# A change to a kernel

A Trainium2 kernel in raw Bass. Each change is traced through the code before it is run; then its result is given, and at the end why.

## The inputs

The reference program's inputs, by name, type and shape:

~~~text
L0_attn_x: float32 [8, 256, 128]
L0_attn_Wqa: float32 [128, 64]
L0_attn_Wqb: float32 [64, 128]
L0_attn_Wkva: float32 [128, 32]
L0_attn_Wkvb: float32 [32, 64]
L0_attn_Wout: float32 [128, 128]
L0_attn_bout: float32 [128]
L0_ffn_wqkv: float32 [2, 128, 1536]
L0_ffn_q_scale: float32 [2, 64]
L0_ffn_k_scale: float32 [2, 64]
L0_ffn_wo: float32 [2, 512, 128]
L0_ffn_ln_g: float32 [2, 128]
L0_ffn_ln_b: float32 [2, 128]
L0_ffn_w1: float32 [2, 128, 682]
L0_ffn_b1: float32 [2, 682]
L0_ffn_w2: float32 [2, 341, 128]
L0_ffn_b2: float32 [2, 128]
~~~

## The kernel

This version passes the check below. Parts that the changes do not touch are left out, as marked.

~~~python
import numpy as np
import concourse.bass as bass
from concourse import mybir
from contextlib import ExitStack
FP32 = mybir.dt.float32
BF16 = mybir.dt.bfloat16
ALU = mybir.AluOpType
ACT = mybir.ActivationFunctionType
AX = mybir.AxisListType
PARTS = 128
BATCH, SEQ, DIM = 8, 256, 128
TILES = SEQ // PARTS
# ... lines 13 to 18 left out
SPLIT = 3
A_STACK = SPLIT * SPLIT * A_D
A_COLS = PARTS // A_GROUP
DEPTH, HEADS, HD = 2, 8, 64
WINDOW = 64
INNER = HEADS * HD
# ... lines 25 to 27 left out
HCH = [(c, min(PARTS, HID - c)) for c in range(0, HID, PARTS)]
NCH = len(HCH)
GROUPS = BATCH // 2
GT = 2 * TILES
# ... lines 32 to 42 left out
def shape_constants():
# ... lines 44 to 65 left out
    scale = base[None, :] ** ((t - f(SEQ // 2)) / f(WINDOW // 2))[:, None]
    for n, (lo, hi) in enumerate(((cos, cos), (-sin, sin))):
        tab = np.concatenate([lo, hi], 1)
        both = np.stack([tab * np.tile(scale, 2), tab / np.tile(scale, 2)], 1).astype(f)
# ... lines 70 to 72 left out
ONE = 1
# ... lines 74 to 84 left out
def build_program(nc, a, out):
    ctx = ExitStack()
    with ctx:
# ... lines 88 to 103 left out
        minus_half = sb("minus_half", [PARTS, 16])
        x_all = sb("x_all", [PARTS, BATCH, TILES, DIM])
        xT = sb("xT", [PARTS, BATCH, SEQ])
# ... lines 107 to 151 left out
        hT = sb("hT", [PARTS, SEQ])
        sq = sb("sq", [PARTS, 2, INNER])
# ... lines 154 to 159 left out
        v_b = [sb(f"v_b{i}", [PARTS, TILES, INNER]) for i in range(2)]
# ... lines 161 to 172 left out
        ln_g = sb("ln_g", [PARTS, 1])
        ln_b = sb("ln_b", [PARTS, 1])
        hTf = sb("hTf", [PARTS, 2, SEQ])
        stf = sb("stf", [PARTS, GT, 6])
        mvf = sb("mvf", [PARTS, GT, 2])
        vef = sb("vef", [PARTS, GT])
        rsf = sb("rsf", [PARTS, GT])
        yf = sb("yf", [PARTS, GT, DIM])
        yfT = sb("yfT", [PARTS, GT * PARTS])
# ... lines 182 to 189 left out
        bank = [pb(f"bank{i}", [PARTS, 1024]) for i in range(4)]
# ... lines 191 to 194 left out
        def S(name):
            if name not in names:
                names[name] = sem(name)
            return names[name]
        block = ctx.enter_context(nc.Block())
        def plain(eng):
            eng.sem_inc(S("plain"), 1)
# ... lines 202 to 210 left out
        USES_B = [(0, (0, 2, 4, 6)), (0, (1, 3, 5, 7)), (1, (0, 2)), (1, (1, 3)), (1, (4, 6)), (1, (5, 7))]
        NUB = len(USES_B)
        sc_b = [full(2), full(3), full(4)]
        pj = bank[0]
# ... lines 215 to 222 left out
        lnf = [full(0), full(1)]
# ... lines 224 to 226 left out
        def _(e):
# ... lines 228 to 237 left out
            def load_layer(l, first=False):
# ... lines 239 to 244 left out
                e.dma_start(scales[:, 0, :], a["L0_ffn_q_scale"][one, :].broadcast_to([PARTS, HD])).then_inc(ld_att, 16)
                e.dma_start(scales[:, 1, :], a["L0_ffn_k_scale"][one, :].broadcast_to([PARTS, HD])).then_inc(ld_att, 16)
                if not first:
                    e.wait_ge(S("f_x"), ONE + l * GROUPS)
# ... lines 249 to 258 left out
                e.dma_start(ln_g[:, :], a["L0_ffn_ln_g"][one, :].rearrange("o p -> p o")).then_inc(ld_ffn, 16)
                e.dma_start(ln_b[:, :], a["L0_ffn_ln_b"][one, :].rearrange("o p -> p o")).then_inc(ld_ffn, 16)
# ... lines 261 to 270 left out
            with e.Fori(0, GROUPS) as g:
                e.wait_ge(S("last_done"), g + 1)
                e.dma_start(out[bass.ds(g * 2, 2), :, :].rearrange("b (t p) d -> p (b t) d", p=PARTS),
                            xl[:, bass.ds(g, 1), :, :].rearrange("p o t d -> p (o t) d")).then_inc(st_out, 16)
            e.wait_ge(st_out, 16 * GROUPS)
        FFN_LOADS = 1 + 3 * NCH + 3
        @block.tensor
        def _(t):
# ... lines 279 to 301 left out
            def a_stack_t(b, k):
# ... lines 303 to 308 left out
                dst = full(6 + k % 2).bitcast(BF16)
# ... lines 310 to 313 left out
            def a_scores_q(b, par, u, prev=False):
# ... lines 315 to 325 left out
                dst = full(u % 2)
# ... lines 327 to 333 left out
            def a_turn_m(b):
                t.wait_ge(S("a_mp"), ONE + b + 1)
                plain(t)
                dst = full(0).bitcast(BF16)
# ... lines 338 to 341 left out
            def a_scores_k(b, par, u):
# ... lines 343 to 350 left out
                dst = full(2 + u % 2)
# ... lines 352 to 355 left out
            def a_values(b, par, g):
                t.wait_ge(S("a_exp"), ONE + b * NK + 3 * g + 3)
                if g == 0:
                    t.wait_ge(S("a_v"), ONE + b + 1)
                    t.wait_ge(S("a_yin"), ONE + b)
                dst = full(4 + g // 2)[:, (g % 2) * SEQ:(g % 2 + 1) * SEQ]
                for kt in range(TILES):
                    for i in range(A_GROUP):
                        h = g * A_GROUP + i
                        src = pT_k0[:, h, :] if kt == 0 else pT_k1[:, h, :]
# ... lines 366 to 392 left out
            def a_step(b, par, prev, one, two):
                nxt = 1 - par
                if two:
                    a_norm_t(b + 2)
                for u in range(NK):
# ... lines 398 to 404 left out
                    if two and u in (9, 10):
                        a_stack_t(b + 2, u - 9)
                if two:
# ... lines 408 to 411 left out
                if two:
# ... lines 413 to 415 left out
                if two:
                    a_stack_t(b + 2, 4)
                a_turn_back(b)
                if two:
# ... lines 420 to 433 left out
                a_stack_t(1, k)
            a_step(0, 0, False, True, True)
            with t.Fori(0, (BATCH - 4) // 2) as j:
                a_step(2 * j + 1, 1, True, True, True)
                a_step(2 * j + 2, 0, True, True, True)
            a_step(BATCH - 3, 1, True, True, True)
# ... lines 440 to 459 stand in the diff
                t.wait_ge(S("b_qkr"), ONE + 2 * i + n + 1)
                for c in range(2):
                    if n == 0:
                        t.wait_ge(S("b_v"), ONE + 2 * i + c + 1)
                    else:
                        t.wait_ge(S("b_trT_out"), ONE + 4 * i + c + 1)
                    for p in range(PAIRS):
                        m = t.transpose(pj[:, c * 512 + p * PARTS:c * 512 + (p + 1) * PARTS],
                                        rc[:, n, c, p * PARTS:(p + 1) * PARTS], ident)
                    m.then_inc(S("b_trT"), 1)
            def b_scores(x, par, u):
                qt, heads = USES_B[u]
                nk = keys_b(qt)
                if u == 0:
                    t.wait_ge(S("b_trT_out"), ONE + 4 * x + 4)
                t.wait_ge(S("b_exp"), ONE + x * NUB + (u - 2 if u >= 2 else 0))
                dst = sc_b[u % 3]
                mask = mask_b0[:, :, :] if qt == 0 else mask_b1[:, :, :]
                k0, k1 = (0, PARTS) if qt == 0 else (WINDOW, SEQ)
                t.matmul(dst[:, 0:len(heads) * nk], ident_h[:, :], mask.rearrange("p a b -> p (a b)"),
                         start=True, stop=False, skip_group_check=True)
                for n, h in enumerate(heads):
                    r = (h % 2) * HD
                    m = t.matmul(dst[:, n * nk:(n + 1) * nk],
                                 qkT[par][r:r + HD, 0, h // 2, qt * PARTS:(qt + 1) * PARTS],
                                 qkT[par][r:r + HD, 1, h // 2, k0:k1], start=False, stop=True,
                                 skip_group_check=True)
                m.then_inc(S("b_sc"), 1)
            def b_turn_p(i, par, h):
                t.wait_ge(S("b_p"), ONE + i * HEADS + h + 1)
                t.wait_ge(S("b_pT_act" if h % 2 == 0 else "b_pT_dve"), ONE + i * (HEADS // 2) + h // 2)
                dst = pt_b[h % 2]
                t.transpose(dst[:, 0:PARTS], p_b0[par][:, h, :], ident)
                for kb in range(2):
                    m = t.transpose(dst[:, (kb + 1) * PARTS:(kb + 2) * PARTS],
                                    p_b1[par][:, h, kb * PARTS:(kb + 1) * PARTS], ident)
                m.then_inc(S("b_pT"), 1)
            def b_values(i, par, p):
                t.wait_ge(S("b_pT_act"), ONE + i * (HEADS // 2) + p + 1)
                t.wait_ge(S("b_pT_dve"), ONE + i * (HEADS // 2) + p + 1)
                if p == 0:
                    t.wait_ge(S("b_x"), ONE + i)
                if p == 2:
                    t.wait_ge(S("b_o"), ONE + 2 * i + 1)
                for kb in range(2):
                    q0 = kb * PARTS
                    for k in range(2):
                        h = 2 * p + k
                        src = pT_b[:, h % 4, 0:SEQ] if kb == 0 else pT_b[:, h % 4, SEQ:SEQ + PARTS]
                        m = t.matmul(ov_b[k * HD:(k + 1) * HD, (p % 2) * SEQ + q0:(p % 2) * SEQ + SEQ],
                                     v_b[par][:, kb, h * HD:(h + 1) * HD], src, start=(kb == 0), stop=(kb == 1),
                                     skip_group_check=True)
                m.then_inc(S("b_pv"), 1)
            def b_out(i):
                t.wait_ge(S("b_o"), ONE + 2 * i + 2)
# ... lines 515 to 526 stand in the diff
                if one:
                    b_turn_qk(i + 1, 0)
                b_values(i, par, 1)
                b_turn_p(i, par, 4)
# ... lines 531 to 536 stand in the diff
                if one:
                    b_scores(i + 1, nxt, 0)
# ... lines 539 to 558 stand in the diff
                m.then_inc(S("f_h"), 1)
            def f_back_t(i):
                t.wait_ge(S("f_y"), ONE + i + 1)
                t.wait_ge(S("f_yT"), ONE + i)
                for n in range(GT):
                    m = t.transpose(lnf[1][:, n * PARTS:(n + 1) * PARTS], yf[:, n, :], ident)
                m.then_inc(S("f_ty"), 1)
            def f_up(i, c):
                if c == 0:
                    t.wait_ge(S("f_yT"), ONE + i + 1)
                h0, n = HCH[c]
                use = i * NCH + c
                if c < 2:
                    t.wait_ge(S("f_act"), ONE + i * NCH)
                else:
                    t.wait_ge(S("f_act"), ONE + i * NCH + c - 1)
                for half in range(2):
                    col = (1 - half) * HID + h0
                    m = t.matmul(up[half][c % 2][0:n, :], w1[:, col:col + n], yfT[:, :], start=True, stop=True)
                    m.then_inc(S("f_up"), 1)
            def f_down(i, c):
                h0, n = HCH[c]
                t.wait_ge(S("f_act"), ONE + i * NCH + c + 1)
                if c == 0:
                    t.wait_ge(S("f_x"), ONE + i)
                m = t.matmul(down[:, :], w2[0:n, c, :], act[0:n, c, :], start=(c == 0), stop=(c == NCH - 1))
# ... lines 585 to 624 stand in the diff
            t.wait_ge(S("f_x"), ONE + DEPTH * GROUPS)
            for g in range(GROUPS):
                for n in range(GT):
                    m = t.transpose(full(g)[:, n * PARTS:(n + 1) * PARTS],
                                    xT[:, 2 * g + n // TILES, (n % TILES) * PARTS:(n % TILES + 1) * PARTS], ident)
                m.then_inc(S("last_t"), 1)
# ... lines 631 to 637 stand in the diff
            s.activation(wkvaT[:, :], full(0)[0:A_KVL, PARTS:2 * PARTS], ACT.Copy).then_inc(S("w_copied"), 1)
            s.wait_ge(S("w_prod"), 1)
            s.activation(w_a[:, 0:DIM], full(1)[:, 0:DIM], ACT.Copy).then_inc(S("w_ready"), 1)
            s.activation(w_a[:, DIM:A_W].rearrange("p (c x) -> p c x", c=2),
                         full(1)[:, DIM:A_W].rearrange("p (x c) -> p c x", c=2), ACT.Copy).then_inc(S("w_ready"), 1)
            def a_xnT(b):
                s.wait_ge(S("a_xnT"), ONE + b + 1)
                s.wait_ge(S("a_qkv"), ONE + b)
                s.activation(xnT[:, :], full(7)[:, 0:SEQ], ACT.Copy).then_inc(S("a_xnT_out"), 1)
            def a_stack(b, n):
# ... lines 648 to 650 left out
                s.activation(stack[:, n, 0:A_HEADS, :, :, :].rearrange("p h i j d -> p (h i) j d"),
                             parts[:, n, 0:A_HEADS, :, :].rearrange("p h i d -> p (h i) d").unsqueeze(2)
                             .broadcast_to([PARTS, rows, SPLIT, A_D]), ACT.Copy)
                s.activation(stack[:, n, A_HEADS:A_QK, :, :, :].rearrange("p h i j d -> p h i (j d)"),
                             parts[:, n, A_HEADS:A_QK, :, :].rearrange("p h j d -> p h (j d)").unsqueeze(2)
                             .broadcast_to([PARTS, A_KV, SPLIT, SPLIT * A_D]), ACT.Copy)\
                    .then_inc(S("a_stack"), 1)
            def a_stack_out(b, par, k, first=False):
                n, h0, hs = STACKS[k]
                s.wait_ge(S("a_st"), ONE + b * NS + k + 1)
                if not first:
                    s.wait_ge(S("a_p2"), ONE + (b - 2) * NK + (NK // 2 if h0 == 0 else NK))
                src = full(6 + k % 2).bitcast(BF16)[0:A_STACK, 0:hs * PARTS].rearrange("p (h q) -> p h q", h=hs)
                s.activation(qkT_a[par][0:A_STACK, h0:h0 + hs, n * PARTS:(n + 1) * PARTS], src, ACT.Copy)\
                    .then_inc(S("a_st_out"), 1)
            def a_mT_out(b, first=False):
                s.wait_ge(S("a_mT"), ONE + b + 1)
                if not first:
                    s.wait_ge(ld_m, b * M_LOADS)
                s.activation(mT[:, :], full(0).bitcast(BF16)[0:SPLIT * A_HEADS, 0:SEQ], ACT.Copy)\
                    .then_inc(S("a_mT_out"), 1)
            def a_exp(b, u):
# ... lines 673 to 676 left out
                dst = pT_k0[:, h0:h0 + nh, :] if kt == 0 else pT_k1[:, h0:h0 + nh, :]
# ... lines 678 to 684 left out
            def a_oT(b):
                s.wait_ge(S("a_oT"), ONE + b + 1)
                s.wait_ge(S("a_y"), ONE + b)
                s.activation(oT_a[:, :], full(4)[:, 0:SEQ], ACT.Copy).then_inc(S("a_oT_out"), 1)
# ... lines 689 to 692 left out
            def a_step(b, par, prev, one, two):
# ... lines 694 to 703 left out
                if two:
# ... lines 705 to 708 left out
                if two:
# ... lines 710 to 712 left out
                if two:
# ... lines 714 to 720 left out
            for k in range(NS):
                a_stack_out(0, 0, k, first=True)
# ... lines 723 to 725 left out
            a_mT_out(0, first=True)
            for k in range(NS):
                a_stack_out(1, 1, k, first=True)
            a_step(0, 0, False, True, True)
            with s.Fori(0, (BATCH - 4) // 2) as j:
# ... lines 731 to 733 left out
            a_step(BATCH - 2, 0, True, True, False)
            a_step(BATCH - 1, 1, True, False, False)
            a_h0T(BATCH - 1)
            def b_hT(i, b):
                s.wait_ge(S("b_vp"), ONE + 2 * i)
# ... lines 739 to 754 stand in the diff
                    if n == 0 and c == 0:
                        s.wait_ge(S("b_sc"), ONE + done(x, NUB, first))
                    s.activation(qkT[par][:, c, :, n * PARTS:(n + 1) * PARTS],
                                 pj[:, c * 512:(c + 1) * 512].rearrange("p (a q) -> p a q", a=PAIRS),
                                 ACT.Copy).then_inc(S("b_trT_out"), 1)
            def b_exp(x, par, u, first=False):
                qt, heads = USES_B[u]
                s.wait_ge(S("b_sc"), ONE + x * NUB + u + 1)
                s.wait_ge(S("b_nm"), ONE + x * NUB + u + 1)
                if u == 0:
                    s.wait_ge(S("b_pT"), ONE + done(x, HEADS, first))
                nk = keys_b(qt)
                for n, h in enumerate(heads):
                    m = s.activation(p_slice_b(par, qt, h), sc_b[u % 3][:, n * nk:(n + 1) * nk], ACT.Exp,
                                     bias=nm_b[par][:, qt, h:h + 1], scale=r_q8[par][:, qt, h:h + 1],
                                     accum_out=sum_b[par][:, qt, h:h + 1])
                m.then_inc(S("b_exp"), 1)
            def b_pT_out(i, h):
                s.wait_ge(S("b_pT"), ONE + i * HEADS + h + 1)
                if h >= 4:
                    s.wait_ge(S("b_pv"), ONE + i * PAIRS + h // 2 - 1)
                s.activation(pT_b[:, h % 4, :], pt_b[h % 2][:, 0:PARTS + SEQ], ACT.Copy).then_inc(S("b_pT_act"), 1)
            def b_o(i, k):
                s.wait_ge(S("b_pv"), ONE + i * PAIRS + 2 * k + 2)
                s.wait_ge(S("b_y"), ONE + i)
                s.activation(oT_b[:, 2 * k:2 * k + 2, :], ov_b[:, :].rearrange("p (a q) -> p a q", a=2), ACT.Copy)\
                    .then_inc(S("b_o"), 1)
            def b_step(i, b, par, one, two):
                nxt = 1 - par
                b_pT_out(i, 0)
                if one:
                    b_v(i + 1, nxt)
                b_pT_out(i, 2)
                if one:
                    b_qkT(i + 1, nxt, 0)
                b_pT_out(i, 4)
                b_o(i, 0)
                if one:
                    b_qkT(i + 1, nxt, 1)
                b_pT_out(i, 6)
                if two:
                    b_hT(i + 2, b + 2)
                    b_sq(i + 2, 0)
                if one:
                    b_exp(i + 1, nxt, 0)
# ... lines 800 to 869 stand in the diff
            for par in range(2):
                m = v.memset(p_b1[par][:, :, 0:WINDOW], 0.0)
            m.then_inc(S("b_zero"), 1)
            v.memset(hTf[64:128, :, 0:1], 0.0).then_inc(S("f_zero"), 1)
            for par in range(2):
# ... lines 875 to 890 left out
            def a_stats(k, b0, b1):
# ... lines 892 to 902 left out
                v.tensor_scalar(ve[:, b0:b1, :], mv[:, b0:b1, :, 1], EPS, None, ALU.add).then_inc(S("a_ve"), 1)
            def a_norm(b):
                one = bass.ds(b, 1)
# ... lines 906 to 910 left out
            def a_rope(b):
                v.wait_ge(S("a_qkv"), ONE + b + 1)
                v.wait_ge(S("a_v"), ONE + b)
# ... lines 914 to 921 left out
            def a_split(b):
# ... lines 923 to 926 left out
                for i in range(SPLIT - 1):
                    own_x.step(v.tensor_copy(parts[:, :, :, i, :], rest[:, :, :, :]))
                    last = i == SPLIT - 2
# ... lines 930 to 962 left out
            def a_stats_of(b, k, src):
# ... lines 964 to 970 left out
                v.tensor_scalar(ve2[:, :], mv2[:, :, 1], EPS, None, ALU.add).then_inc(S("a_ve2"), 1)
# ... lines 972 to 979 left out
            def a_x1(b):
                v.wait_ge(S("a_rs2"), ONE + 2 * b + 1)
# ... lines 982 to 990 left out
            def a_h0(b):
                v.wait_ge(S("a_rs2"), ONE + 2 * b + 2)
# ... lines 993 to 1037 left out
            with v.Fori(1, BATCH - 2) as b:
# ... lines 1039 to 1044 left out
            def l_tables(l):
                v.wait_ge(ld_att, l * 64 + 64)
                v.wait_ge(S("b_rot"), ONE + l * (BATCH * TILES))
                for n in range(TILES):
                    v.tensor_tensor(tab_c[:, n, :, :], rot_raw[:, 0, n, :, :], scales[:, :, :], ALU.mult)
                    for k in range(2):
                        o = slice(k * (HD // 2), (k + 1) * (HD // 2))
                        p = slice((1 - k) * (HD // 2), (2 - k) * (HD // 2))
                        m = v.tensor_tensor(tab_s[:, n, :, o], rot_raw[:, 1, n, :, o], scales[:, :, p], ALU.mult)
                m.then_inc(S("b_tab"), 1)
                v.wait_ge(S("b_tab"), ONE + l + 1)
            def b_norms(i, n):
                v.wait_ge(S("b_sq"), ONE + 2 * i + n + 1)
                v.wait_ge(S("b_r"), ONE + 2 * i)
                v.tensor_reduce(ss[:, n, :], sq[:, :, :].rearrange("p c (h d) -> p (c h) d", d=HD), AX.X, ALU.add)\
# ... lines 1060 to 1070 stand in the diff
                for k in range(2):
                    o = slice(k * (HD // 2), (k + 1) * (HD // 2))
                    p = slice((1 - k) * (HD // 2), (2 - k) * (HD // 2))
                    m = v.tensor_tensor(dst[:, :, :, o], src[:, :, :, p],
                                        tab_s[:, n, :, o].unsqueeze(2).broadcast_to([PARTS, 2, HEADS, HD // 2]), ALU.mult)
                m.then_inc(S("b_rot"), 1)
            def b_r8(x, par, first=False):
                v.wait_ge(S("b_r"), ONE + 2 * x + 2)
                v.wait_ge(S("b_exp"), ONE + done(x, NUB, first))
                v.tensor_scalar(r_q8[par][:, :, :], r_qk[:, :, 0:HEADS], QK_SCALE, None, ALU.mult)\
                    .then_inc(S("b_r8"), 1)
            def b_max(x, par, u):
                qt, heads = USES_B[u]
                nk = keys_b(qt)
                v.wait_ge(S("b_sc"), ONE + x * NUB + u + 1)
                hs = slice(heads[0], heads[-1] + 1, 2)
                v.tensor_reduce(mx_b[par][:, qt, hs],
                                sc_b[u % 3][:, 0:len(heads) * nk].rearrange("p (h k) -> p h k", k=nk),
                                AX.X, ALU.max).then_inc(S("b_mx"), 1)
                v.wait_ge(S("b_mx"), ONE + x * NUB + u + 1)
                v.scalar_tensor_tensor(out=nm_b[par][:, qt, hs], in0=mx_b[par][:, qt, hs], scalar=-1.0,
                                       in1=r_q8[par][:, qt, hs], op0=ALU.mult, op1=ALU.mult).then_inc(S("b_nm"), 1)
            def b_probs(i, par, k):
                v.wait_ge(S("b_exp"), ONE + i * NUB + (4 if k == 0 else 6))
# ... lines 1095 to 1097 left out
                for h in range(h0, h0 + 4):
                    for qt in range(2):
                        m = v.tensor_scalar(p_slice_b(par, qt, h), p_slice_b(par, qt, h),
                                            inv_b[par][:, qt, h:h + 1], None, ALU.mult)
                    m.then_inc(S("b_p"), 1)
            def b_pT_out(i, h):
                v.wait_ge(S("b_pT"), ONE + i * HEADS + h + 1)
                if h >= 4:
                    v.wait_ge(S("b_pv"), ONE + i * PAIRS + h // 2 - 1)
                v.tensor_copy(pT_b[:, h % 4, :], pt_b[h % 2][:, 0:PARTS + SEQ]).then_inc(S("b_pT_dve"), 1)
            def b_x(i, b):
# ... lines 1109 to 1144 stand in the diff
                    m = v.bn_stats(stf[:, n, :], lnf[0][:, n * PARTS:(n + 1) * PARTS])
                m.then_inc(S("f_st"), 1)
                v.wait_ge(S("f_st"), ONE + i + 1)
                plain(v)
                for n in range(GT):
                    m = v.bn_aggr(mvf[:, n, :], stf[:, n, :])
                m.then_inc(S("f_mv"), 1)
                v.wait_ge(S("f_mv"), ONE + i + 1)
                v.tensor_scalar(vef[:, :], mvf[:, :, 1], EPS, None, ALU.add).then_inc(S("f_ve"), 1)
            def f_norm(i):
                v.wait_ge(S("f_rs"), ONE + i + 1)
                v.wait_ge(S("f_ty"), ONE + i)
                for n in range(GT):
# ... lines 1158 to 1163 stand in the diff
                v.wait_ge(S("f_gate"), ONE + i * NCH + c + 1)
                v.wait_ge(S("f_down"), ONE + i)
                v.scalar_tensor_tensor(out=act[0:n, c, :], in0=up[1][c % 2][0:n, :], scalar=b1[0:n, 0, c:c + 1],
                                       in1=gate[0:n, c, :], op0=ALU.add, op1=ALU.mult).then_inc(S("f_act"), 1)
            def f_x(i, g):
                v.wait_ge(S("f_down"), ONE + i + 1)
                x = xT[:, bass.ds(g * 2, 2), :].rearrange("p o s -> p (o s)")
# ... lines 1171 to 1205 stand in the diff
            for g in range(GROUPS):
                v.wait_ge(S("last_t"), g + 1)
                for n in range(GT):
                    m = v.bn_stats(stl[:, g, n, :], full(g)[:, n * PARTS:(n + 1) * PARTS])
            m.then_inc(S("last_st"), 1)
            v.wait_ge(S("last_st"), 1)
            for g in range(GROUPS):
                for n in range(GT):
# ... lines 1214 to 1216 left out
            v.tensor_scalar(vel[:, :], mvl[:, :, :, 1].rearrange("p g t -> p (g t)"), EPS, None, ALU.add)\
                .then_inc(S("last_ve"), 1)
            v.wait_ge(S("last_rs"), 1)
            for g in range(GROUPS):
                for n in range(GT):
                    m = v.tensor_scalar(xl[:, g, n, :], full(g)[:, n * PARTS:(n + 1) * PARTS], mvl[:, g, n, 0:1],
                                        rsl[:, g * GT + n:g * GT + n + 1], ALU.subtract, ALU.mult)
                m.then_inc(S("last_n"), 1)
                v.wait_ge(S("last_n"), g + 1)
                v.tensor_tensor(xl[:, g, :, :], xl[:, g, :, :],
                                x_all[:, 2 * g:2 * g + 2, :, :].rearrange("p b t d -> p (b t) d"), ALU.add)\
                    .then_inc(S("last_done"), 1)
        @block.gpsimd
        def _(g):
            for name in ("a_v a_rs2 b_r b_add b_qkr f_rs").split():
                g.sem_inc(S(name), ONE)
            g.wait_ge(S("half"), 1)
            def a_rs(k, b0, b1):
                g.wait_ge(S("a_ve"), k + 1)
                w = (b1 - b0) * TILES
                g.tensor_tensor(rs1[:, b0:b1, :].rearrange("p b t -> p (b t)"),
                                ve[:, b0:b1, :].rearrange("p b t -> p (b t)"), minus_half[:, 0:w], ALU.pow)\
                    .then_inc(S("a_rs"), 1)
            def a_v(b, par, first=False):
                g.wait_ge(S("a_rope"), ONE + b + 1)
                if not first:
                    g.wait_ge(S("a_pv"), ONE + (b - 1) * A_KV)
                plain(g)
                g.tensor_copy(v_a[par][:, :, :, 0:A_D], v_new[:, :, :].rearrange("p t (h d) -> p t h d", d=A_D))\
                    .then_inc(S("a_v"), 1)
            def a_rs2(b):
                for k in range(2):
                    g.wait_ge(S("a_ve2"), ONE + 2 * b + k + 1)
                    g.tensor_tensor(rs2[:, :], ve2[:, :], minus_half[:, 0:TILES], ALU.pow).then_inc(S("a_rs2"), 1)
            def a_step(b, par, prev, one):
                if one:
                    a_v(b + 1, 1 - par)
                if prev:
                    a_rs2(b - 1)
# ... lines 1256 to 1258 left out
            a_v(0, 0, first=True)
            a_step(0, 0, False, True)
            with g.Fori(0, (BATCH - 2) // 2) as j:
# ... lines 1262 to 1264 left out
            a_rs2(BATCH - 1)
            def b_norm(i, n):
                g.wait_ge(S("b_n2"), ONE + 2 * i + n + 1)
                g.wait_ge(S("b_r8"), ONE + i)
                g.tensor_tensor(r_qk[:, n, :], ss[:, n, :], minus_half[:, :], ALU.pow).then_inc(S("b_r"), 1)
                g.wait_ge(S("b_rot"), ONE + 2 * i + n + 1)
                g.tensor_tensor(rc[:, n, :, :], rc[:, n, :, :], rs[:, n, :, :], ALU.add).then_inc(S("b_add"), 1)
                g.wait_ge(S("b_add"), ONE + 2 * i + n + 1)
# ... lines 1273 to 1286 stand in the diff
        "L0_ffn_wqkv", "L0_ffn_q_scale", "L0_ffn_k_scale", "L0_ffn_wo", "L0_ffn_ln_g", "L0_ffn_ln_b", "L0_ffn_w1",
        "L0_ffn_b1", "L0_ffn_w2", "L0_ffn_b2"]
def kernel(**inputs):
    import numpy as _np
    import concourse.bacc as _bacc
    from concourse import mybir as _mybir
# ... lines 1293 to 1302 left out
    out = nc.dram_tensor("out_dram", (BATCH, SEQ, DIM), _mybir.dt.float32, kind="ExternalOutput").ap()
# ... lines 1304 to 1306 left out
~~~

## The check

Each version is built for the chip and then run in the instruction-level simulator with its race detector on. The run must end, and the outputs must be finite and agree with the reference within bounds. A version can fail by a data race, a semaphore race, a deadlock, NaN or inf, wrong values, a read of memory that it has not written, or a refusal by the build. The simulator fills memory that was never written with NaN and refuses most reads of bytes that still belong to an earlier tile.

## Change 1, to the kernel above

~~~diff
--- before.py
+++ after.py
@@ -440,20 +440,22 @@
             a_step(BATCH - 2, 0, True, True, False)
             a_step(BATCH - 1, 1, True, False, False)
             a_h0(BATCH - 1)
-            def b_proj(i, n):
+            def b_proj(i, n, dst=pj, fresh=False):
                 if n == 0:
                     t.wait_ge(S("b_hT"), ONE + 2 * i + 2)
+                if n == 0 and not fresh:
                     t.wait_ge(S("b_trT_out"), ONE + 4 * i)
-                else:
+                elif n == 1 and not fresh:
                     t.wait_ge(S("b_rot"), ONE + 2 * i + 1)
                 for c in range(2):
-                    m = t.matmul(pj[:, c * INNER:(c + 1) * INNER], hT[:, n * PARTS:(n + 1) * PARTS],
+                    m = t.matmul(dst[:, c * INNER:(c + 1) * INNER], hT[:, n * PARTS:(n + 1) * PARTS],
                                  wqkv[:, c * INNER:(c + 1) * INNER], start=True, stop=True)
                 m.then_inc(S("b_qk"), 1)
-            def b_v(i):
-                t.wait_ge(S("b_rot"), ONE + 2 * i + 2)
-                for n in range(TILES):
-                    m = t.matmul(pj[:, n * INNER:(n + 1) * INNER], hT[:, n * PARTS:(n + 1) * PARTS],
+            def b_v(i, dst=pj, fresh=False):
+                if not fresh:
+                    t.wait_ge(S("b_rot"), ONE + 2 * i + 2)
+                for n in range(TILES):
+                    m = t.matmul(dst[:, n * INNER:(n + 1) * INNER], hT[:, n * PARTS:(n + 1) * PARTS],
                                  wqkv[:, 2 * INNER:3 * INNER], start=True, stop=True)
                     m.then_inc(S("b_vp"), 1)
             def b_turn_qk(i, n):
@@ -515,12 +517,15 @@
                 for p in range(PAIRS):
                     m = t.matmul(ov_b[:, 0:SEQ], wo[:, p, :], oT_b[:, p, :], start=(p == 0), stop=(p == PAIRS - 1))
                 m.then_inc(S("b_y"), 1)
-            def b_step(i, par, one, two):
+            def b_step(i, par, one, two, group=None):
                 nxt = 1 - par
+                last = group is not None
                 if one:
                     b_v(i + 1)
                 b_turn_p(i, par, 0)
                 b_turn_p(i, par, 1)
+                if last:
+                    f_norm_t(group)
                 b_values(i, par, 0)
                 b_turn_p(i, par, 2)
                 b_turn_p(i, par, 3)
@@ -531,6 +536,8 @@
                 b_turn_p(i, par, 5)
                 if one:
                     b_turn_qk(i + 1, 1)
+                if last:
+                    f_back_t(group)
                 b_values(i, par, 2)
                 b_turn_p(i, par, 6)
                 b_turn_p(i, par, 7)
@@ -539,20 +546,19 @@
                 if two:
                     b_proj(i + 2, 0)
                 b_values(i, par, 3)
+                if last:
+                    f_up(group, 0)
                 if one:
                     b_scores(i + 1, nxt, 1)
-                if one:
                     b_scores(i + 1, nxt, 2)
+                if two:
+                    b_proj(i + 2, 1)
                 b_out(i)
                 if one:
-                    b_scores(i + 1, nxt, 3)
-                if two:
-                    b_proj(i + 2, 1)
-                if one:
-                    b_scores(i + 1, nxt, 4)
-                    b_scores(i + 1, nxt, 5)
+                    for u in range(3, NUB):
+                        b_scores(i + 1, nxt, u)
             def f_norm_t(i):
-                t.wait_ge(S("f_hT"), ONE + 4 * i + 4)
+                t.wait_ge(S("f_hT"), ONE + i + 1)
                 t.wait_ge(S("f_y"), ONE + i)
                 for n in range(GT):
                     m = t.transpose(lnf[0][:, n * PARTS:(n + 1) * PARTS], hTf[:, n // TILES, (n % TILES) * PARTS:(n % TILES + 1) * PARTS], ident)
@@ -585,40 +591,42 @@
                 if c == NCH - 1:
                     m.then_inc(S("f_down"), 1)
             def f_body(i, more):
-                f_up(i, 0)
                 f_up(i, 1)
                 if more:
                     f_norm_t(i + 1)
                 f_up(i, 2)
                 f_down(i, 0)
+                if more:
+                    f_back_t(i + 1)
                 f_down(i, 1)
                 f_down(i, 2)
                 if more:
-                    f_back_t(i + 1)
+                    f_up(i + 1, 0)
             with t.Fori(0, DEPTH) as l:
                 i0 = l * BATCH
+                g0 = l * GROUPS
                 t.wait_ge(ld_att, l * 64 + 64)
                 t.wait_ge(S("a_h0T_out"), ONE + BATCH)
-                t.wait_ge(S("f_x"), ONE + l * GROUPS)
-                b_proj(i0, 0)
-                b_proj(i0, 1)
-                b_v(i0)
+                t.wait_ge(S("f_x"), ONE + g0)
+                b_proj(i0, 0, bank[0], fresh=True)
+                b_proj(i0, 1, bank[1], fresh=True)
+                b_v(i0, bank[2], fresh=True)
+                b_proj(i0 + 1, 0, bank[3], fresh=True)
                 b_turn_qk(i0, 0)
                 b_turn_qk(i0, 1)
-                b_proj(i0 + 1, 0)
+                for u in range(3):
+                    b_scores(i0, 0, u)
                 b_proj(i0 + 1, 1)
-                for u in range(NUB):
+                for u in range(3, NUB):
                     b_scores(i0, 0, u)
                 with t.Fori(0, (BATCH - 2) // 2) as j:
                     b_step(i0 + 2 * j, 0, True, True)
                     b_step(i0 + 2 * j + 1, 1, True, True)
                 b_step(i0 + (BATCH - 2), 0, True, False)
-                b_step(i0 + (BATCH - 1), 1, False, False)
-                g0 = l * GROUPS
                 t.wait_ge(ld_ffn, (l + 1) * (16 * FFN_LOADS))
+                b_step(i0 + (BATCH - 1), 1, False, False, g0)
                 t.wait_ge(S("b_x"), ONE + i0 + BATCH)
-                f_norm_t(g0)
-                f_back_t(g0)
+                plain(t)
                 with t.Fori(0, GROUPS - 1) as g:
                     f_body(g0 + g, True)
                 f_body(g0 + (GROUPS - 1), False)
@@ -631,7 +639,7 @@
         @block.scalar
         def _(s):
             for name in ("a_xnT_out a_stack a_st_out a_mT_out a_exp a_ov a_oT_out a_h0T_out b_hT b_sq b_v b_trT_out b_exp b_pT_act b_o "
-                         "f_hT f_yT f_gate").split():
+                         "f_gate").split():
                 s.sem_inc(S(name), ONE)
             s.wait_ge(S("w_t"), 1)
             s.activation(wqaT[:, :], full(0)[0:A_QL, 0:PARTS], ACT.Copy).then_inc(S("w_copied"), 1)
@@ -739,16 +747,16 @@
                 src = xT[:, bass.ds(b, 1), :].rearrange("p o s -> p (o s)")
                 s.activation(hT[0:64, :], src[0:64, :], ACT.Copy).then_inc(S("b_hT"), 1)
                 s.activation(hT[64:128, 1:SEQ], src[64:128, 0:SEQ - 1], ACT.Copy).then_inc(S("b_hT"), 1)
-            def b_sq(i, n):
+            def b_sq(i, n, src=pj):
                 s.wait_ge(S("b_qk"), ONE + 2 * i + n + 1)
                 s.wait_ge(S("b_ss"), ONE + 2 * i + n)
-                s.activation(sq[:, :, :].rearrange("p c n -> p (c n)"), pj[:, :], ACT.Square).then_inc(S("b_sq"), 1)
-            def b_v(x, par, first=False):
+                s.activation(sq[:, :, :].rearrange("p c n -> p (c n)"), src[:, :], ACT.Square).then_inc(S("b_sq"), 1)
+            def b_v(x, par, src=pj, first=False):
                 for n in range(TILES):
                     s.wait_ge(S("b_vp"), ONE + 2 * x + n + 1)
                     if n == 0:
                         s.wait_ge(S("b_pv"), ONE + done(x, PAIRS, first))
-                    s.activation(v_b[par][:, n, :], pj[:, n * INNER:(n + 1) * INNER], ACT.Copy).then_inc(S("b_v"), 1)
+                    s.activation(v_b[par][:, n, :], src[:, n * INNER:(n + 1) * INNER], ACT.Copy).then_inc(S("b_v"), 1)
             def b_qkT(x, par, n, first=False):
                 for c in range(2):
                     s.wait_ge(S("b_trT"), ONE + 4 * x + 2 * n + c + 1)
@@ -800,70 +808,51 @@
                 b_o(i, 1)
                 if one:
                     b_exp(i + 1, nxt, 1)
+                if two:
+                    b_sq(i + 2, 1)
+                if one:
                     b_exp(i + 1, nxt, 2)
-                if two:
-                    b_sq(i + 2, 1)
-                if one:
                     b_exp(i + 1, nxt, 3)
                     b_exp(i + 1, nxt, 4)
                     b_exp(i + 1, nxt, 5)
-            def f_hT(i, g):
-                s.wait_ge(S("f_h"), ONE + i)
-                src = xT[:, bass.ds(g * 2, 2), :]
-                for n in range(2):
-                    s.activation(hTf[0:64, n, :], src[0:64, n, :], ACT.Copy).then_inc(S("f_hT"), 1)
-                    s.activation(hTf[64:128, n, 1:SEQ], src[64:128, n, 0:SEQ - 1], ACT.Copy).then_inc(S("f_hT"), 1)
-            def f_yT(i):
-                s.wait_ge(S("f_ty"), ONE + i + 1)
-                s.wait_ge(S("f_up"), ONE + i * (2 * NCH))
-                s.activation(yfT[:, :], lnf[1], ACT.Identity, bias=ln_b[:, 0:1], scale=ln_g[:, 0:1])\
-                    .then_inc(S("f_yT"), 1)
             def f_gate(i, c):
                 h0, n = HCH[c]
                 s.wait_ge(S("f_up"), ONE + i * (2 * NCH) + 2 * c + 1)
                 s.wait_ge(S("f_act"), ONE + i * NCH)
                 s.activation(gate[0:n, c, :], up[0][c % 2][0:n, :], ACT.Gelu, bias=b1[0:n, 1, c:c + 1])\
                     .then_inc(S("f_gate"), 1)
-            def f_body(i, g, more):
-                if more:
-                    f_hT(i + 1, g + 1)
+            def f_body(i):
                 for c in range(NCH):
                     f_gate(i, c)
-                if more:
-                    f_yT(i + 1)
             with s.Fori(0, DEPTH) as l:
                 i0 = l * BATCH
                 s.wait_ge(S("b_zero"), 2)
                 s.wait_ge(S("f_x"), ONE + l * GROUPS)
                 s.wait_ge(S("a_h0T_out"), ONE + BATCH)
                 b_hT(i0, 0)
-                b_sq(i0, 0)
-                b_sq(i0, 1)
-                b_v(i0, 0, first=True)
+                b_sq(i0, 0, bank[0])
+                b_sq(i0, 1, bank[1])
+                b_v(i0, 0, bank[2], first=True)
+                b_hT(i0 + 1, 1)
+                b_sq(i0 + 1, 0, bank[3])
                 b_qkT(i0, 0, 0, first=True)
                 b_qkT(i0, 0, 1, first=True)
-                b_hT(i0 + 1, 1)
-                b_sq(i0 + 1, 0)
+                b_exp(i0, 0, 0, first=True)
                 b_sq(i0 + 1, 1)
-                for u in range(NUB):
-                    b_exp(i0, 0, u, first=True)
+                for u in range(1, NUB):
+                    b_exp(i0, 0, u)
                 with s.Fori(0, (BATCH - 2) // 2) as j:
                     b_step(i0 + 2 * j, 2 * j, 0, True, True)
                     b_step(i0 + 2 * j + 1, 2 * j + 1, 1, True, True)
                 b_step(i0 + (BATCH - 2), BATCH - 2, 0, True, False)
                 b_step(i0 + (BATCH - 1), BATCH - 1, 1, False, False)
-                g0 = l * GROUPS
                 s.wait_ge(ld_ffn, (l + 1) * (16 * FFN_LOADS))
-                s.wait_ge(S("b_x"), ONE + i0 + BATCH)
-                f_hT(g0, 0)
-                f_yT(g0)
-                with s.Fori(0, GROUPS - 1) as g:
-                    f_body(g0 + g, g, True)
-                f_body(g0 + (GROUPS - 1), GROUPS - 1, False)
+                with s.Fori(0, GROUPS) as g:
+                    f_body(l * GROUPS + g)
         @block.vector
         def _(v):
             for name in ("a_xn a_rope a_parts a_mx a_mp a_inv a_o a_yin a_ve2 a_h0 b_tab b_ss b_n2 b_rot b_r8 b_scq b_mx b_nm b_inv "
-                         "b_p b_pT_dve b_x f_st f_mv f_ve f_y f_act f_x").split():
+                         "b_p b_pT_dve b_x f_st f_mv f_hT f_ve f_y f_yT f_act f_x").split():
                 v.sem_inc(S(name), ONE)
             v.memset(minus_half[:, :], -0.5).then_inc(S("half"), 1)
             v.memset(hT[64:128, 0:1], 0.0).then_inc(S("b_zero"), 1)
@@ -1060,11 +1049,11 @@
                     .then_inc(S("b_ss"), 1)
                 v.wait_ge(S("b_ss"), ONE + 2 * i + n + 1)
                 v.tensor_scalar(ss[:, n, :], ss[:, n, :], TINY, None, ALU.max).then_inc(S("b_n2"), 1)
-            def b_rot(i, n):
+            def b_rot(i, n, bank_qk=pj):
                 v.wait_ge(S("b_trT"), ONE + 4 * i)
                 v.wait_ge(S("b_qkr"), ONE + 2 * i)
                 v.wait_ge(S("b_sq"), ONE + 2 * i + n + 1)
-                src = pj[:, :].rearrange("p (c h d) -> p c h d", c=2, d=HD)
+                src = bank_qk[:, :].rearrange("p (c h d) -> p c h d", c=2, d=HD)
                 v.tensor_tensor(rc[:, n, :, :].rearrange("p c (h d) -> p c h d", d=HD), src,
                                 tab_c[:, n, :, :].unsqueeze(2).broadcast_to([PARTS, 2, HEADS, HD]), ALU.mult)
                 dst = rs[:, n, :, :].rearrange("p c (h d) -> p c h d", d=HD)
@@ -1109,36 +1098,47 @@
                 v.wait_ge(S("b_y"), ONE + i + 1)
                 x = xT[:, bass.ds(b, 1), :].rearrange("p o s -> p (o s)")
                 v.tensor_tensor(x, ov_b[:, 0:SEQ], x, ALU.add).then_inc(S("b_x"), 1)
-            def b_step(i, b, par, one, two):
+            def b_step(i, b, par, one, two, group=None):
                 nxt = 1 - par
+                last = group is not None
                 b_probs(i, par, 0)
+                if last:
+                    f_hT(group, 0)
+                b_pT_out(i, 1)
                 if one:
                     b_norms(i + 1, 1)
-                b_pT_out(i, 1)
                 b_probs(i, par, 1)
-                for h in (3, 5):
-                    b_pT_out(i, h)
+                b_pT_out(i, 3)
+                if last:
+                    f_stats(group)
+                b_pT_out(i, 5)
+                if last:
+                    f_norm(group)
                 if one:
                     b_r8(i + 1, nxt)
                 b_pT_out(i, 7)
+                if last:
+                    f_yT(group)
                 if one:
                     b_max(i + 1, nxt, 0)
                 if two:
                     b_rot(i + 2, 0)
                 if one:
                     b_max(i + 1, nxt, 1)
-                if one:
                     b_max(i + 1, nxt, 2)
+                if two:
+                    b_norms(i + 2, 0)
+                    b_rot(i + 2, 1)
                 b_x(i, b)
-                if two:
-                    b_norms(i + 2, 0)
-                if one:
-                    b_max(i + 1, nxt, 3)
-                if two:
-                    b_rot(i + 2, 1)
-                if one:
-                    b_max(i + 1, nxt, 4)
-                    b_max(i + 1, nxt, 5)
+                if one:
+                    for u in range(3, NUB):
+                        b_max(i + 1, nxt, u)
+            def f_hT(i, g):
+                v.wait_ge(S("f_h"), ONE + i)
+                plain(v)
+                src = xT[:, bass.ds(g * 2, 2), :]
+                v.tensor_copy(hTf[0:64, :, :], src[0:64, :, :])
+                v.tensor_copy(hTf[64:128, :, 1:SEQ], src[64:128, :, 0:SEQ - 1]).then_inc(S("f_hT"), 1)
             def f_stats(i):
                 v.wait_ge(S("f_h"), ONE + i + 1)
                 for n in range(GT):
@@ -1158,6 +1158,10 @@
                     m = v.tensor_scalar(yf[:, n, :], lnf[0][:, n * PARTS:(n + 1) * PARTS], mvf[:, n, 0:1],
                                         rsf[:, n:n + 1], ALU.subtract, ALU.mult)
                 m.then_inc(S("f_y"), 1)
+            def f_yT(i):
+                v.wait_ge(S("f_ty"), ONE + i + 1)
+                v.wait_ge(S("f_up"), ONE + i * (2 * NCH))
+                v.tensor_scalar(yfT[:, :], lnf[1], ln_g[:, 0:1], ln_b[:, 0:1], ALU.mult, ALU.add).then_inc(S("f_yT"), 1)
             def f_act(i, c):
                 h0, n = HCH[c]
                 v.wait_ge(S("f_up"), ONE + i * (2 * NCH) + 2 * c + 2)
@@ -1171,35 +1175,39 @@
                 v.scalar_tensor_tensor(out=x, in0=down[:, :], scalar=b2[:, 0:1], in1=x, op0=ALU.add, op1=ALU.add)\
                     .then_inc(S("f_x"), 1)
             def f_body(i, g, more):
+                if more:
+                    f_hT(i + 1, g + 1)
                 f_act(i, 0)
+                if more:
+                    f_stats(i + 1)
                 f_act(i, 1)
                 if more:
-                    f_stats(i + 1)
+                    f_norm(i + 1)
                 f_act(i, 2)
                 if more:
-                    f_norm(i + 1)
+                    f_yT(i + 1)
                 f_x(i, g)
             with v.Fori(0, DEPTH) as l:
                 i0 = l * BATCH
+                g0 = l * GROUPS
                 l_tables(l)
                 for n in range(TILES):
-                    b_rot(i0, n)
+                    b_rot(i0, n, bank[n])
                     b_norms(i0, n)
                 b_r8(i0, 0, first=True)
-                b_rot(i0 + 1, 0)
+                b_rot(i0 + 1, 0, bank[3])
                 b_norms(i0 + 1, 0)
+                for u in range(3):
+                    b_max(i0, 0, u)
                 b_rot(i0 + 1, 1)
-                for u in range(NUB):
+                for u in range(3, NUB):
                     b_max(i0, 0, u)
                 with v.Fori(0, (BATCH - 2) // 2) as j:
                     b_step(i0 + 2 * j, 2 * j, 0, True, True)
                     b_step(i0 + 2 * j + 1, 2 * j + 1, 1, True, True)
                 b_step(i0 + (BATCH - 2), BATCH - 2, 0, True, False)
-                b_step(i0 + (BATCH - 1), BATCH - 1, 1, False, False)
-                g0 = l * GROUPS
                 v.wait_ge(ld_ffn, (l + 1) * (16 * FFN_LOADS))
-                f_stats(g0)
-                f_norm(g0)
+                b_step(i0 + (BATCH - 1), BATCH - 1, 1, False, False, g0)
                 with v.Fori(0, GROUPS - 1) as g:
                     f_body(g0 + g, g, True)
                 f_body(g0 + (GROUPS - 1), GROUPS - 1, False)
@@ -1273,14 +1281,15 @@
                 k = rc[:, n, 1, :].rearrange("p (h d) -> p h d", d=HD)
                 g.tensor_tensor(k, k, r_qk[:, n, HEADS:2 * HEADS].unsqueeze(2).broadcast_to([PARTS, HEADS, HD]),
                                 ALU.mult).then_inc(S("b_qkr"), 1)
+            def f_rs(i):
+                g.wait_ge(S("f_ve"), ONE + i + 1)
+                g.tensor_tensor(rsf[:, :], vef[:, :], minus_half[:, 0:GT], ALU.pow).then_inc(S("f_rs"), 1)
             with g.Fori(0, DEPTH) as l:
                 with g.Fori(0, BATCH) as b:
                     for n in range(TILES):
                         b_norm(l * BATCH + b, n)
                 with g.Fori(0, GROUPS) as q:
-                    i = l * GROUPS + q
-                    g.wait_ge(S("f_ve"), ONE + i + 1)
-                    g.tensor_tensor(rsf[:, :], vef[:, :], minus_half[:, 0:GT], ALU.pow).then_inc(S("f_rs"), 1)
+                    f_rs(l * GROUPS + q)
             g.wait_ge(S("last_ve"), 1)
             g.tensor_tensor(rsl[:, :], vel[:, :], minus_half[:, :], ALU.pow).then_inc(S("last_rs"), 1)
 _INS = ["L0_attn_x", "L0_attn_Wqa", "L0_attn_Wqb", "L0_attn_Wkva", "L0_attn_Wkvb", "L0_attn_Wout", "L0_attn_bout",
~~~

### Trace

1. Hunks in order.
 - Tensor `b_proj`/`b_v`: gain `dst` and `fresh`; `fresh` drops the `b_trT_out`/`b_rot` waits.
 - Tensor `b_step`: gains `group`, places `f_norm_t`, `f_back_t`, `f_up(group, 0)`, and moves `b_proj(i + 2, 1)` ahead of `b_out`.
 - `f_norm_t`: waits `f_hT` at one per group instead of four.
 - Tensor `f_body` and layer loop: `f_up(i + 1, 0)` at the tail; the prologue spreads over `bank[0]` to `bank[3]`.
 - Scalar: `f_hT` and `f_yT` leave; `b_sq`/`b_v` take `src`; prologue and step reordered.
 - Vector: `f_hT`, `f_yT` arrive; `b_rot` takes a bank; steps reordered.
 - Gpsimd: `f_rs` is wrapped only.

2. Prologue banks. Each `bank[i]` is 1024 fp32, 4 KiB, so two PSUM banks; every matmul writes 512 columns, exactly one of them. Are all eight free at layer start? For l=1, `t.wait_ge(S("f_x"), ONE + g0)` demands four `f_x`; each follows `f_down`, which follows `f_act`, which follows `f_gate`, and `f_yT` precedes `f_x` on Vector. All FFN readers are finished. For l=0, `a_h0T_out >= ONE + BATCH` ends the attention chain; the attention bodies are partly left out, but that wait follows the last `a_h0` transposes, themselves fed by the last normalisations.

3. First trip, i0=0, counts above ONE. Tensor writes qk(0,0) to bank[0], qk(0,1) to bank[1], v(0) to bank[2]. Scalar `b_sq(0,0)` reads bank[0]; Vector `b_rot(0,0,bank[0])` waits `b_sq` 1; `b_norms` raises `b_ss` 1, releasing `b_sq(0,1)`. `b_v(0)` reads bank[2]. `b_hT(1,1)` waits `b_vp` 2, so hT is no longer read by batch 0. Tensor then fills bank[3] with qk(1,0). `b_sq(1,0,bank[3])` waits `b_qk` 3 and `b_ss` 2, both reachable. The names agree: writer and both readers use the same bank in each case.

4. Does `b_turn_qk(0,0)` overwrite bank[0] early? It waits `b_qkr` 1, which gpsimd raises after `b_rot` 1, and `b_rot` waited `b_sq`. Both readers are done. `b_turn_qk(0,1)` waits `b_trT_out` for the copied halves.

5. Scores at 2, 3 and 4 (`sc_b = [full(2), full(3), full(4)]`), which by size are bank[1] and half of bank[2]. `b_scores(0,0,0)` waits `b_trT_out` 4, which follows `b_qkr` 2 and hence both reads of bank[1]. Bank[2] is read by `b_v`, and `b_turn_qk(0, 0)` has waited `b_v` 1 and 2. No overlap remains.

6. `b_proj(1,1)` goes to pj after three scores, waiting only `b_rot` 3. pj then holds the transposes of batch 0; their readers are covered by the `b_trT_out` 4 wait made by score 0 on the same queue. Its turn needs `b_rot(1,0)`, which waits `b_trT` 4 and `b_sq` 3; neither depends on a later score. Vector does `b_max` 0 to 2, then `b_rot(1,1)`; Scalar does exp 0, then `b_sq(1,1)`, whose `b_ss` 3 comes from `b_norms(1,0)`, already earlier. Score 3 waits `b_exp` 1. No cycle. `b_exp(u>=1)` without `first` loses nothing, since only `if u == 0` uses it.

7. When does bank[3] pass to later tiles? The first `b_step` opens with `b_v(1)` waiting `b_rot` 4, so `b_rot(1,0,bank[3])` has completed before any `b_turn_p` or `b_values`.

8. Middle trip, i=3, two true. Tensor: score(4,0), proj(5,0), values 3, scores 1 and 2, proj(5,1), out, scores 3 to 5. proj(5,1) needs `b_rot(5,0)`, issued after `b_max(4,0)`. Scalar: `b_sq(5,0)`, exp 0, `b_o(3,1)`, exp 1, `b_sq(5,1)`. That last waits `b_ss` 11 from `b_norms(5,0)`, which follows `b_max(4,2)`; score 2 needs only exp counts already reached. `b_rot(5,1)` then waits `b_sq(5,1)`, and `b_x(3)` comes after; `b_out` needs `b_o`, which Scalar issued before exp 1. `b_norms(4,1)` now follows `b_pT_out(3,1)`, which needs only turn 1. It runs.

9. Last step, i=7, g0=0. Vector `f_hT(0,0)` reads xT of batches 0 and 1. Are those `b_x` writes complete, rather than merely issued earlier? `b_values(2..)` waits `b_x` and leads through `b_pv`, `b_o`, `b_y` to Vector waits, so yes. Group 3's batches 6 and 7 are read in trip g=2; Tensor's `b_x >= ONE + i0 + BATCH` precedes `f_up(g0, 1)`, which Vector awaited in `f_act`. Column 0 keeps the `f_zero` memset, an earlier Vector write. Only the second copy of `f_hT` increments; the Trainium skill's PSUM page states that Vector's queue is strict FIFO and that updates fire on completion, and the copies touch disjoint partitions.

10. Progress there: `f_norm_t` follows turn 1; `f_stats` waits `f_h`; `f_rs` needs gpsimd past `b_norm(7,1)`, released in step 6; `f_norm` then raises `f_y`; `f_back_t` precedes values 2; `f_yT` waits `f_ty` after `b_pT_out(7)`, whose turn 7 follows values 2, which needs only pT 5 and `b_o` 1. `f_up(0,0)` gets `f_yT` 1. `lnf` is full(0)/full(1), pj's space, idle after the `b_trT_out` wait of batch 7.

11. Does `f_up(0,0)` strike a live PSUM bank? It writes `up[0][0]` and `up[1][0]` before `b_x(7)`. Score banks are read out, because `b_probs` needs all six exps. The `pt_b` tiles are read out too: `b_values` p=3 waits four of both pT counts. Only `ov_b` is still live. The lines that lay out `up`, `down`, `pt_b` and `ov_b` are left out, so this stays open; `f_up(0,1)` and `f_down` remain behind the `b_x` wait.

12. FFN body, i=0. `f_norm_t(1)` waits `f_y` 1 (lnf[0] read) and `f_hT` 2. `f_hT(1)` waits `f_h` 1 before replacing hTf. `f_back_t(1)` waits `f_y` 2 and `f_yT` 1; `f_norm(1)` sits after `f_act` 1, whose `f_up` is already issued. `f_yT(1)` waits `f_up` 2*NCH, so yfT is unread. `f_up(1,0)` waits `f_act` NCH, freeing both parities. At the last trip `more` is false and group 3's `f_up(3,0)` was done by trip 2.

13. Removed Scalar `b_x` wait: remaining `f_gate` reads only `up`, `b1`, and has `f_up` and `ld_ffn`. `f_hT` and `f_yT` initial ONE moves to Vector, their only incrementer. `f_yT` on Vector computes `lnf[1]*ln_g + ln_b`: one PSUM tensor, fp32 pointer scalars, SBUF output, all legal; the values match the old ACTIVATE. The `ld_ffn` waits move up one step; the printed load waits name only `f_x`, so no cycle shows.

14. Weighing: no printed line yields a fault. The riskiest access is `f_up(group, 0)` into the attention banks; the pT waits of `b_values` close all but `ov_b`, whose placement is unseen. The prologue's four banks close by `f_x`, `b_trT_out` and `b_rot`. The forecast is a pass.

Verdict before the run: it passes the check (chance of passing: 79 in 100).

### Result

The version passed the check.

## Why change 1 passed

A near version failed with a data race:

~~~text
RaceCondition: Serialization hazard (Pool instruction with Q7 core 4 reading SBUF partitions 64-79 then Pool instruction with Q7 core 0 reading SBUF partitions 64-79): the earlier instruction is Pool instruction #79 and engine Pool is only synchronized with Pool instructions through #78 when the current instruction issues; two Q7 cores both reading, or both writing, the same 16 SBUF partitions at the same time can corrupt data and hang the Pool engine (seen on trn2 hardware). Make the Pool engine wait for the earlier instruction's completion before it issues the current one.
Earlier instruction:
[cut]
~~~

From that version to this one (the hunks that bear on the fault; 3 others are left out):

~~~diff
--- before.py
+++ after.py
@@ -1102,4 +1103,6 @@
                 last = group is not None
                 b_probs(i, par, 0)
+                if last:
+                    f_hT(group, 0)
                 b_pT_out(i, 1)
                 if one:
@@ -1131,4 +1134,10 @@
                     for u in range(3, NUB):
                         b_max(i + 1, nxt, u)
+            def f_hT(i, g):
+                v.wait_ge(S("f_h"), ONE + i)
+                plain(v)
+                src = xT[:, bass.ds(g * 2, 2), :]
+                v.tensor_copy(hTf[0:64, :, :], src[0:64, :, :])
+                v.tensor_copy(hTf[64:128, :, 1:SEQ], src[64:128, :, 0:SEQ - 1]).then_inc(S("f_hT"), 1)
             def f_stats(i):
                 v.wait_ge(S("f_h"), ONE + i + 1)
@@ -1167,4 +1176,6 @@
                     .then_inc(S("f_x"), 1)
             def f_body(i, g, more):
+                if more:
+                    f_hT(i + 1, g + 1)
                 f_act(i, 0)
                 if more:
@@ -1271,10 +1282,4 @@
                 g.tensor_tensor(k, k, r_qk[:, n, HEADS:2 * HEADS].unsqueeze(2).broadcast_to([PARTS, HEADS, HD]),
                                 ALU.mult).then_inc(S("b_qkr"), 1)
-            def f_hT(i, q):
-                g.wait_ge(S("f_h"), ONE + i)
-                plain(g)
-                src = xT[:, bass.ds(q * 2, 2), :]
-                g.tensor_copy(hTf[0:64, :, :], src[0:64, :, :])
-                g.tensor_copy(hTf[64:128, :, 1:SEQ], src[64:128, :, 0:SEQ - 1]).then_inc(S("f_hT"), 1)
             def f_rs(i):
                 g.wait_ge(S("f_ve"), ONE + i + 1)
@@ -1284,13 +1289,6 @@
                     for n in range(TILES):
                         b_norm(l * BATCH + b, n)
-                i0 = l * BATCH
-                g0 = l * GROUPS
-                g.wait_ge(S("b_x"), ONE + i0 + 2)
-                f_hT(g0, 0)
-                f_rs(g0)
-                g.wait_ge(S("b_x"), ONE + i0 + BATCH)
-                with g.Fori(1, GROUPS) as q:
-                    f_hT(g0 + q, q)
-                    f_rs(g0 + q)
+                with g.Fori(0, GROUPS) as q:
+                    f_rs(l * GROUPS + q)
             g.wait_ge(S("last_ve"), 1)
             g.tensor_tensor(rsl[:, :], vel[:, :], minus_half[:, :], ALU.pow).then_inc(S("last_rs"), 1)
~~~

The easiest place to break was the copy that fills `hTf`, now moved off Scalar. Its upper half starts at partition 64. In this version `f_hT` runs on Vector: `v.tensor_copy(hTf[64:128, :, 1:SEQ], src[64:128, :, 0:SEQ - 1])`.

The near version issued the same two copies from gpsimd. By the settled rule, Pool cores count from the operand's start partition. A Pool instruction starting at partition 0 over 128 partitions therefore reads 64-79 with core 4, while the upper copy reads them with core 0. That is the pair of cores in the message.

The later instruction is likely the upper copy. The earlier one, #79, is likely the layer's last full-height `b_norm` multiply; the message does not name them. In the near version the first `f_hT` of a layer waited only for two batches of `b_x` and for `f_h`, and neither wait covers the layer's last `b_qkr` completion.

With the copies gone, the printed Pool instructions work on full-height tiles from partition 0, so each core keeps its own 16 partitions. On Vector, `v.wait_ge(S("f_h"), ONE + i)` guards the overwrite of `hTf`, and `t.wait_ge(S("f_hT"), ONE + i + 1)` guards the read. The rule comes from the message and the settled core count. A chip run is not run.

The trace in hindsight. The forecast was right. In step 13 only Tensor's and Vector's `ld_ffn` waits move up; Scalar's stays after its last `b_step`.

Step 9 decided the near version's place: `f_hT` on Vector, its `b_x` chain and its single increment. Recounts hold: `b_hT(1,1)` waits `b_vp` 2, `b_sq(5,1)` waits `b_ss` 11, and score 3 of batch 0 waits `b_exp` 1.

No step asks why the copies sit on Vector rather than Pool, so the core hazard went unexamined.

Step 11 left open whether `f_up(group, 0)` meets `ov_b`; the pass settles that in the checker. Steps 5, 10 and 11 rest on the left-out definitions of `full`, `up`, `pt_b` and `ov_b`. Step 2 rests partly on left-out attention bodies, and step 13 on left-out load lines.

To carry over. When a copy moves between engines, check its start partition: on Pool, an instruction starting at 64 next to one that starts at 0 and spans 128 partitions puts two Q7 cores on the same 16 partitions, and where both read or both write them, the earlier one's completion needs a wait or an explicit drain before the later one.
